# A change to a kernel

A Trainium2 kernel in Tile for eight cores. Each change is traced through the code before it is run; then its result is given, and at the end why.

## The reference

~~~python
import numpy as np
import jax
import jax.numpy as jnp
def _softmax(x, axis=-1):
    return jax.nn.softmax(x, axis=axis)
def _gelu(x):
    return jax.nn.gelu(x, approximate=True)
def _silu(x):
    return jax.nn.silu(x)
def _sigmoid(x):
    return jax.nn.sigmoid(x)
def _layernorm(x, axis=-1, eps=1e-05):
    m = jnp.mean(x, axis=axis, keepdims=True)
    v = jnp.var(x, axis=axis, keepdims=True)
    return (x - m) / jnp.sqrt(v + eps)
def _scatter_add(tgt, idx, src, axis=0):
    return tgt.at[idx].add(src)
def _segment_sum(src, seg, n):
    return jax.ops.segment_sum(src, seg, n)
kernel_name = 'mk_flamingo_gated_d1_seqx_r4_17a505'
def setup_float32(seed: int=0):
    np.random.seed(seed)
    _w = jnp.asarray
    def _rec_inputs():
        import jax
        import jax.numpy as jnp
        _rk = jax.random.key(0)
        x = 7.22e-05 + 1 * jax.random.normal(jax.random.fold_in(_rk, 1), (8, 112, 256), jnp.float32)
        _lenS = 112 - jax.random.randint(jax.random.fold_in(_rk, 7), (8,), 0, max(1, 112 // 4) + 1, jnp.int32)
        _lenS2 = 375 - jax.random.randint(jax.random.fold_in(_rk, 8), (8,), 0, max(1, 375 // 4) + 1, jnp.int32)
        _ctx_1024P = jax.random.normal(jax.random.fold_in(_rk, 11), (8, 16, 256), jnp.float32)
        _ctx_1024c = jax.random.dirichlet(jax.random.fold_in(_rk, 511), 0.3 * jnp.ones((16,), jnp.float32), (8, 375))
        _ctx_1024t = jnp.einsum('bsk,bkd->bsd', _ctx_1024c, _ctx_1024P)
        _ctx_1024t = _ctx_1024t * jax.lax.rsqrt(jnp.mean(jnp.square(_ctx_1024t)) + 1e-12) * 0.953939
        ctx_1024 = -4.77421e-07 + 0.031248 * (_ctx_1024t + 0.3 * jax.random.normal(jax.random.fold_in(_rk, 611), (8, 375, 256), jnp.float32))
        _g = jax.random.normal(jax.random.fold_in(_rk, 9001), (2, 1), jnp.float32)
        _g = jnp.sign(_g) * jnp.maximum(jnp.abs(_g), 1.0) + (_g == 0) * 1.0
        g_xattn = _g[0]
        g_ffn = _g[1]
        return (x, ctx_1024, g_xattn, g_ffn)
    x, ctx_1024, g_xattn, g_ffn = _rec_inputs()
    def _L0_xattn_setup():
        import jax, jax.numpy as jnp
        import numpy as np
        E, T, H, F = (8, 256, 256, 1024)
        key = jax.random.key(0)
        k1, k2, k3 = jax.random.split(key, 3)
        x = jax.random.normal(k1, (E, T, H), dtype=jnp.float32)
        w1 = jax.random.normal(k2, (E, F, H), dtype=jnp.float32) * (1.0 / np.sqrt(H))
        w2 = jax.random.normal(k3, (E, F, H), dtype=jnp.float32) * (1.0 / np.sqrt(F))
        return {'x': x, 'w1': w1, 'w2': w2}
    _L0_xattn_all = _L0_xattn_setup()
    _L0_xattn_in = {k: v for k, v in _L0_xattn_all.items() if k in ()}
    del _L0_xattn_all
    def _L0_ffn_setup():
        import jax, jax.numpy as jnp
        import numpy as np
        B, S, D, H, E = (4, 512, 256, 1024, 8)
        key = jax.random.key(0)
        ks = jax.random.split(key, 8)
        s_d = 1.0 / np.sqrt(D)
        s_h = 1.0 / np.sqrt(H)
        return {'x': jax.random.normal(ks[0], (B, S, D), dtype=jnp.float32), 'gate_w': jax.random.uniform(ks[1], (E, D), jnp.float32, -s_d, s_d), 'gate_b': jax.random.uniform(ks[2], (E,), jnp.float32, -s_d, s_d), 'w1': jax.random.uniform(ks[3], (E, H, D), jnp.float32, -s_d, s_d), 'b1': jax.random.uniform(ks[4], (E, H), jnp.float32, -s_d, s_d), 'w2': jax.random.uniform(ks[5], (E, D, H), jnp.float32, -s_h, s_h), 'b2': jax.random.uniform(ks[6], (E, D), jnp.float32, -s_h, s_h)}
    _L0_ffn_all = _L0_ffn_setup()
    _L0_ffn_in = {k: v for k, v in _L0_ffn_all.items() if k in ('gate_w', 'gate_b', 'w1', 'b1', 'w2', 'b2')}
    del _L0_ffn_all
    return {'x': x, 'ctx_1024': ctx_1024, 'g_xattn': g_xattn, 'g_ffn': g_ffn, 'L0_ffn_gate_w': _L0_ffn_in['gate_w'], 'L0_ffn_gate_b': _L0_ffn_in['gate_b'], 'L0_ffn_w1': _L0_ffn_in['w1'], 'L0_ffn_b1': _L0_ffn_in['b1'], 'L0_ffn_w2': _L0_ffn_in['w2'], 'L0_ffn_b2': _L0_ffn_in['b2']}
def reference_float32(x, ctx_1024, g_xattn, g_ffn, L0_ffn_gate_w, L0_ffn_gate_b, L0_ffn_w1, L0_ffn_b1, L0_ffn_w2, L0_ffn_b2):
    import jax
    import jax.numpy as jnp
    def _L0_xattn_ref(x, w1, w2):
        import jax, jax.numpy as jnp
        import numpy as np
        E, T, H, F = (8, 256, 256, 1024)
        h = jnp.einsum('eth,efh->etf', x, w1)
        g = jax.nn.gelu(h, approximate=True)
        out = jnp.einsum('etf,efh->eth', g, w2)
        return out
    def _L0_ffn_ref(x, gate_w, gate_b, w1, b1, w2, b2):
        import jax, jax.numpy as jnp
        import numpy as np
        B, S, D, H, E = (4, 512, 256, 1024, 8)
        b, s, d = x.shape
        xf = x.reshape(-1, d)
        logits = xf @ gate_w.T + gate_b
        top1 = jnp.argmax(logits, axis=-1)
        out = jnp.zeros_like(xf)
        n_experts = w1.shape[0]
        for e in range(n_experts):
            h = jax.nn.relu(xf @ w1[e].T + b1[e])
            y = h @ w2[e].T + b2[e]
            out = out + jnp.where((top1 == e)[:, None], y, jnp.zeros((), y.dtype))
        return out.reshape(b, s, d)
    x = x + jnp.tanh(g_xattn[0]) * _L0_xattn_ref(_layernorm(x, axis=-1), ctx_1024, ctx_1024)
    x = x + jnp.tanh(g_ffn[0]) * _L0_ffn_ref(_layernorm(x, axis=-1), L0_ffn_gate_w, L0_ffn_gate_b, L0_ffn_w1, L0_ffn_b1, L0_ffn_w2, L0_ffn_b2)
    return x
_drawn_inputs = setup_float32
def setup_float32(seed=0):
    import zlib
    import numpy as np
    out = dict(_drawn_inputs(seed))
    spreads = {}
    factors = {'L0_ffn_b1': 5.832, 'L0_ffn_b2': 4.603}
    for name, (base, spread) in spreads.items():
        noise = np.random.default_rng([zlib.crc32(name.encode()), seed]).standard_normal(out[name].shape)
        drawn = base * np.exp(spread * noise) if base else spread * noise
        out[name] = jnp.asarray(drawn.astype(out[name].dtype))
    for name, factor in factors.items():
        out[name] = (out[name] * factor).astype(out[name].dtype)
    return out
def setup_inputs():
    return {k: jnp.asarray(v).astype(jnp.bfloat16) for k, v in setup_float32(0).items()}
def reference(**inputs):
    out = reference_float32(**{k: v.astype(jnp.float32) for k, v in inputs.items()})
    return jax.tree.map(lambda v: v.astype(jnp.bfloat16), out)
~~~

## The kernel

This version passes the check below.

~~~python
from concourse import mybir
import concourse.bass as bass
AF = mybir.ActivationFunctionType
OP = mybir.AluOpType
AX = mybir.AxisListType
F32 = mybir.dt.float32
BF = mybir.dt.bfloat16
F16 = mybir.dt.float16
U32 = mybir.dt.uint32
GROUPS = [list(range(8))]
T, D, FC, H, E = 112, 256, 375, 1024, 8
SL = 16
EPS = 1e-5
def input_shard_spec():
    c = ("core_a", "core_b", "hbm")
    return {
        "x": (c, None, None),
        "ctx_1024": (c, None, None),
        "L0_ffn_w1": (c, None, None),
        "L0_ffn_b1": (c, None),
        "L0_ffn_w2": (c, None, None),
        "L0_ffn_b2": (c, None),
    }
def kernel(tc, ins, outs):
    nc = tc.nc
    V, A, P, PE = nc.vector, nc.scalar, nc.gpsimd, nc.tensor
    out = outs[0]
    NM = 3
    CAP = NM * SL
    with (
        tc.sbuf_pool(name="sb", bufs=1) as sb,
        tc.psum_pool(name="pt", bufs=2) as pt,
        tc.psum_pool(name="ps", bufs=1) as ps,
        tc.psum_pool(name="pb", bufs=4) as pb,
    ):
        x_sb = sb.tile([T, D], BF, name="x_sb")
        nc.sync.dma_start(out=x_sb[:], in_=ins["x"][0])
        ctx = sb.tile([125, 3, 264], BF, name="ctx")
        cv = ins["ctx_1024"][0].rearrange("(p c) d -> p c d", c=3)
        A.dma_start(out=ctx[0:112, :, 0:256], in_=cv[0:112])
        nc.sync.dma_start(out=ctx[112:125, :, 0:256], in_=cv[112:125])
        gw = sb.tile([E, D], BF, name="gw")
        nc.sync.dma_start(out=gw[:], in_=ins["L0_ffn_gate_w"][:, :])
        gg = sb.tile([128, 2], BF, name="gg")
        P.dma_start(out=gg[:, 0:1], in_=ins["g_xattn"][:].unsqueeze(0).to_broadcast([128, 1]))
        P.dma_start(out=gg[:, 1:2], in_=ins["g_ffn"][:].unsqueeze(0).to_broadcast([128, 1]))
        gb = sb.tile([T, E], BF, name="gb")
        P.dma_start(out=gb[:], in_=ins["L0_ffn_gate_b"][:].unsqueeze(0).to_broadcast([T, E]))
        w1 = sb.tile([128, 8, D], BF, name="w1")
        nc.sync.dma_start(out=w1[:], in_=ins["L0_ffn_w1"][0].rearrange("(c p) d -> p c d", p=128))
        w2 = sb.tile([128, 2, H], BF, name="w2")
        A.dma_start(out=w2[:], in_=ins["L0_ffn_w2"][0].rearrange("(k p) h -> p k h", p=128))
        b1r = sb.tile([8, 128], BF, name="b1r")
        nc.sync.dma_start(out=b1r[:], in_=ins["L0_ffn_b1"][0].rearrange("(c p) -> c p", p=128))
        b2r = sb.tile([1, D], BF, name="b2r")
        nc.sync.dma_start(out=b2r[:], in_=ins["L0_ffn_b2"][:, :])
        ident = sb.tile([128, 128], BF, name="ident")
        V.memset(ident[:], 0.0)
        P.affine_select(out=ident[:], in_=ident[:], compare_op=OP.not_equal, fill=1.0, base=0,
                        pattern=[[-1, 128]], channel_multiplier=1)
        ones = sb.tile([128, 128], BF, name="ones")
        V.memset(ones[:], 1.0)
        tri = sb.tile([T, T], BF, name="tri")
        P.affine_select(out=tri[:], in_=ones[0:T, 0:T], compare_op=OP.is_gt, fill=0.0, base=0,
                        pattern=[[1, T]], channel_multiplier=-1)
        io = sb.tile([T, NM, E, SL], F16, name="io")
        P.iota(io[:], pattern=[[SL, NM], [128, E], [1, SL]], base=0, channel_multiplier=0,
               allow_small_or_imprecise_dtypes=True)
        io8 = sb.tile([T, E], BF, name="io8")
        P.iota(io8[:], pattern=[[1, E]], base=0, channel_multiplier=0, allow_small_or_imprecise_dtypes=True)
        mhalf = sb.tile([T, 1], F32, name="mhalf")
        V.memset(mhalf[:], -0.5)
        tg = sb.tile([128, 2], F32, name="tg")
        A.activation(tg[:], gg[:], AF.Tanh)
        st1 = sb.tile([T, 6], F32, name="st1")
        V.bn_stats(st1[:], x_sb[:])
        mv1 = sb.tile([T, 2], F32, name="mv1")
        V.bn_aggr(mv1[:], st1[:])
        ve1 = sb.tile([T, 1], F32, name="ve1")
        V.tensor_scalar(ve1[:], mv1[:, 1:2], EPS, None, OP.add)
        rs1 = sb.tile([T, 1], F32, name="rs1")
        P.tensor_tensor(rs1[:], ve1[:], mhalf[:], OP.pow)
        z1 = sb.tile([T, D], BF, name="z1")
        V.tensor_scalar(z1[:], x_sb[:], mv1[:, 0:1], rs1[:], OP.subtract, OP.mult)
        ctxT = sb.tile([128, 2, 3, 125], BF, name="ctxT")
        tctx = pt.tile([128, 2, 3, 128], BF, name="tctx", tag="tp")
        for k in range(2):
            for c in range(3):
                PE.transpose(tctx[:, k, c, 0:125], ctx[:, c, k * 128 : k * 128 + 128], ident[0:125, 0:125])
        A.activation(ctxT[:, 0], tctx[:, 0, :, 0:125], AF.Copy)
        V.tensor_copy(ctxT[:, 1], tctx[:, 1, :, 0:125])
        z1T = sb.tile([128, 2, T], BF, name="z1T")
        tz = pt.tile([128, 2, T], BF, name="tz", tag="tp")
        for k in range(2):
            PE.transpose(tz[:, k, :], z1[:, k * 128 : k * 128 + 128], ident[0:T, 0:T])
        V.tensor_copy(z1T[:], tz[:])
        hp = pb.tile([125, 3, T], F32, name="hp", tag="b")
        for c in range(3):
            for k in range(2):
                PE.matmul(hp[:, c, :], ctxT[:, k, c, :], z1T[:, k, :], start=(k == 0), stop=(k == 1))
        g = sb.tile([125, 3, T], BF, name="g")
        A.activation(g[:], hp[:], AF.Gelu_apprx_tanh)
        xT = sb.tile([128, 2, T], BF, name="xT")
        tx = pt.tile([128, 2, T], BF, name="tx", tag="tp")
        for k in range(2):
            PE.transpose(tx[:, k, :], x_sb[:, k * 128 : k * 128 + 128], ident[0:T, 0:T])
        A.activation(xT[:], tx[:], AF.Copy)
        gwT = sb.tile([128, 2, E], BF, name="gwT")
        tgw = pt.tile([128, 2, E], BF, name="tgw", tag="tp")
        for k in range(2):
            PE.transpose(tgw[:, k, :], gw[:, k * 128 : k * 128 + 128], ident[0:E, 0:E])
        A.activation(gwT[:], tgw[:], AF.Copy)
        gsp = ps.tile([128, 5, E], F32, name="gsp", tag="s")
        for k in range(2):
            PE.matmul(gsp[0:T, 0, :], ones[:, 0:T], gwT[:, k, :], start=(k == 0), stop=(k == 1))
        for k in range(2):
            PE.matmul(gsp[0:T, 1, :], xT[:, k, :], gwT[:, k, :], start=(k == 0), stop=(k == 1))
        for c in range(3):
            for k in range(2):
                PE.matmul(gsp[0:125, 2 + c, :], ctxT[:, k, c, :], gwT[:, k, :], start=(k == 0), stop=(k == 1))
        A.activation(ctx[:, :, 256:264], gsp[0:125, 2:5, :], AF.Copy)
        gsn = sb.tile([T, E], F32, name="gsn")
        A.activation(gsn[:], gsp[0:T, 0, :], AF.Copy, scale=-1.0)
        xe = sb.tile([T, 264], F32, name="xe")
        A.activation(xe[:, 256:264], gsp[0:T, 1, :], AF.Copy)
        P.tensor_copy(xe[:, 0:256], x_sb[:])
        ap_ = pb.tile([T, 264], F32, name="ap_", tag="b")
        for c in range(3):
            PE.matmul(ap_[:], g[:, c, :], ctx[:, c, :], start=(c == 0), stop=(c == 2))
        xm = sb.tile([T, 264], F32, name="xm")
        V.scalar_tensor_tensor(xm[:], ap_[:], tg[0:T, 0:1], xe[:], OP.mult, OP.add)
        st2 = sb.tile([T, 6], F32, name="st2")
        V.bn_stats(st2[:], xm[:, 0:256])
        mv2 = sb.tile([T, 2], F32, name="mv2")
        V.bn_aggr(mv2[:], st2[:])
        ve2 = sb.tile([T, 1], F32, name="ve2")
        V.tensor_scalar(ve2[:], mv2[:, 1:2], EPS, None, OP.add)
        rs2 = sb.tile([T, 1], F32, name="rs2")
        P.tensor_tensor(rs2[:], ve2[:], mhalf[:], OP.pow)
        lc = sb.tile([T, E], F32, name="lc")
        V.scalar_tensor_tensor(lc[:], gsn[:], mv2[:, 0:1], xm[:, 256:264], OP.mult, OP.add)
        lg = sb.tile([T, E], F32, name="lg")
        V.scalar_tensor_tensor(lg[:], lc[:], rs2[:], gb[:], OP.mult, OP.add)
        z2 = sb.tile([T, D], BF, name="z2")
        V.tensor_scalar(z2[:], xm[:, 0:256], mv2[:, 0:1], rs2[:], OP.subtract, OP.mult)
        mx = sb.tile([T, 8], F32, name="mx")
        V.max(mx[:], lg[:])
        mi = sb.tile([T, 8], U32, name="mi")
        V.max_index(mi[:], mx[:], lg[:])
        ef = sb.tile([T, 1], F32, name="ef")
        V.tensor_copy(ef[:], mi[:, 0:1])
        oh = sb.tile([T, E], BF, name="oh")
        V.tensor_scalar(oh[:], io8[:], ef[:], None, OP.is_equal)
        pos = ps.tile([T, E], F32, name="pos", tag="s")
        PE.matmul(pos[:], tri[:], oh[:], start=True, stop=True)
        e128 = sb.tile([T, 1], F32, name="e128")
        V.tensor_scalar(e128[:], ef[:], 128.0, None, OP.mult)
        pj = sb.tile([T, E], F32, name="pj")
        pf = sb.tile([T, 1], F32, name="pf")
        V.scalar_tensor_tensor(pj[:], pos[:], 0.0, oh[:], OP.add, OP.mult, accum_out=pf[:])
        S = sb.tile([T, NM, E, SL], BF, name="S")
        V.tensor_scalar(S[:], io[:], pf[:], e128[:], OP.subtract, OP.is_equal)
        snd = sb.tile([128, E, 2, NM, SL], BF, name="snd")
        rcv = sb.tile([128, E, 2, NM, SL], BF, name="rcv")
        ysb = sb.tile([128, NM, D], BF, name="ysb")
        yr = sb.tile([128, NM, D], BF, name="yr")
        fin = sb.tile([T, D], BF, name="fin")
        every = sb.tile([T, 8, D], BF, name="every")
        for k in range(2):
            dp = pb.tile([128, NM, E, SL], F32, name="dp", tag="b")
            PE.matmul(dp[:], z2[:, k * 128 : k * 128 + 128], S[:], start=True, stop=True)
            if k == 0:
                A.activation(snd[:, :, 0].rearrange("p e m s -> p m e s"), dp[:], AF.Copy)
            else:
                V.tensor_copy(snd[:, :, 1].rearrange("p e m s -> p m e s"), dp[:])
        with tc.collective(replica_groups=GROUPS, shared_outs=[rcv[:], yr[:], every[:]], sems=NM + 2) as cc:
            inc = cc.remote_dma_broadcast_einops(rcv[:], snd[:], remote_sem=cc.sems[0], rearrange="R p S k m f -> S p R k m f")
            cc.wait_inc(cc.sems[0], inc, acquire=[rcv[:]])
            w1T = sb.tile([128, 2, H], BF, name="w1T")
            for k in range(2):
                tw = pt.tile([128, 8, 128], BF, name="tw", tag="tp")
                for c in range(8):
                    PE.transpose(tw[:, c, :], w1[:, c, k * 128 : k * 128 + 128], ident[:])
                for j in range(2):
                    (A.copy if j == 0 else V.tensor_copy)(w1T[:, k, j * 512 : j * 512 + 512], tw[:, 4 * j : 4 * j + 4, :])
            w2T = sb.tile([128, 8, D], BF, name="w2T")
            for q in range(2):
                tw = pt.tile([128, 4, D], BF, name="tw", tag="tp")
                for c in range(4):
                    for k in range(2):
                        cc_ = q * 4 + c
                        PE.transpose(tw[:, c, k * 128 : k * 128 + 128], w2[:, k, cc_ * 128 : cc_ * 128 + 128], ident[:])
                for j in range(2):
                    (A.copy if j == 0 else V.tensor_copy)(w2T[:, q * 4 + 2 * j : q * 4 + 2 * j + 2, :], tw[:, 2 * j : 2 * j + 2, :])
            b1T = sb.tile([128, 8], F32, name="b1T")
            tb = pt.tile([128, 8], BF, name="tb", tag="tp")
            PE.transpose(tb[:], b1r[:], ident[0:8, 0:8])
            A.copy(b1T[:], tb[:])
            ST = sb.tile([128, NM, T], BF, name="ST")
            tst = pt.tile([128, NM, T], BF, name="tst", tag="tp")
            for m in range(NM):
                PE.transpose(tst[:, m, :], S[:, m], ident[0:T, 0:T])
            A.copy(ST[:], tst[:])
            hT = sb.tile([128, 8, NM, E, SL], BF, name="hT")
            for c in range(8):
                fp = pb.tile([128, NM, E, SL], F32, name="fp", tag="b")
                for k in range(2):
                    PE.matmul(fp[:], w1T[:, k, c * 128 : c * 128 + 128], rcv[:, :, k].rearrange("p r m s -> p m r s"), start=(k == 0), stop=(k == 1))
                if c % 2 == 0:
                    A.activation(hT[:, c], fp[:], AF.Relu, bias=b1T[:, c : c + 1])
                else:
                    V.tensor_scalar(hT[:, c], fp[:], b1T[:, c : c + 1], 0.0, OP.add, OP.max)
            for m in range(NM):
                yp = pb.tile([128, D], F32, name="yp", tag="b")
                for c in range(8):
                    PE.matmul(yp[:], hT[:, c, m], w2T[:, c, :], start=(c == 0), stop=False)
                PE.matmul(yp[:], ones[0:1, 0:128], b2r[:], start=False, stop=True)
                if m % 2 == 0:
                    V.tensor_scalar(ysb[:, m, :], yp[:], tg[:, 1:2], None, OP.mult)
                else:
                    A.activation(ysb[:, m, :], yp[:], AF.Copy, scale=tg[:, 1:2])
                inc = cc.remote_dma_broadcast_einops(yr[:, m, :], ysb[:, m, :], remote_sem=cc.sems[1 + m],
                                                     rearrange="R (S a) d -> S (R a) d")
                cc.wait_inc(cc.sems[1 + m], inc, acquire=[yr[:, m, :]])
            op_ = pb.tile([T, D], F32, name="op_", tag="b")
            for m in range(NM):
                PE.matmul(op_[:], ST[:, m, :], yr[:, m, :], start=(m == 0), stop=(m == NM - 1))
            V.tensor_tensor(fin[:], op_[:], xm[:, 0:256], OP.add)
            inc = cc.remote_dma_broadcast_einops(every[:], fin[:], remote_sem=cc.sems[NM + 1], repeat="R p f -> S p R f")
            cc.wait_inc(cc.sems[NM + 1], inc, acquire=[every[:]])
        nc.sync.dma_start(out=out[:].rearrange("r p f -> p r f"), in_=every[:])
~~~

## The check

Each version is built for the chip and then run in the instruction-level simulator with its race detector on. The run must end, and the outputs must be finite and agree with the reference within bounds. A version can fail by a data race, a semaphore race, a deadlock, NaN or inf, wrong values, a read of memory that it has not written, or a refusal by the build. The simulator fills memory that was never written with NaN and refuses most reads of bytes that still belong to an earlier tile. Tile gives a tile its slot at its first write; tiles of one tag take their slots in the order in which the code first writes them, while other ready work may be reordered; a deadlock over slots is found when the kernel is built. The race detector takes semaphore waits and drains, with what follows from them, as order. Queue order serves between TensorE's matmuls and transposes, except in the row-tile case below; on another engine it does not order a compute instruction's write after an earlier compute instruction's read, whatever the distance. It also counts as data races, when nothing orders them, two engines on one PSUM bank and 32-partition quadrant, reads included; two matmuls from different row tiles of one tiling mode into one bank and quadrant; and two Pool instructions in which different Q7 cores both read or both write the same 16 partitions, the cores being counted from each operand's start partition. A wait on an engine's compute instruction covers its earlier compute instructions. Most reads of SBUF or PSUM bytes last written under another tensor's name are refused, padding included.

## Change 1, to the kernel above

~~~diff
--- before.py
+++ after.py
@@ -6,11 +6,12 @@
 F32 = mybir.dt.float32
 BF = mybir.dt.bfloat16
 F16 = mybir.dt.float16
-U32 = mybir.dt.uint32
 GROUPS = [list(range(8))]
-T, D, FC, H, E = 112, 256, 375, 1024, 8
+T, D, H, E = 112, 256, 1024, 8
 SL = 16
+NM = 3
 EPS = 1e-5
+BIG = 4096
 def input_shard_spec():
     c = ("core_a", "core_b", "hbm")
     return {
@@ -25,81 +26,89 @@
     nc = tc.nc
     V, A, P, PE = nc.vector, nc.scalar, nc.gpsimd, nc.tensor
     out = outs[0]
-    NM = 3
-    CAP = NM * SL
+    PIECES = [(0, 1), (1, 3)]
     with (
         tc.sbuf_pool(name="sb", bufs=1) as sb,
         tc.psum_pool(name="pt", bufs=2) as pt,
-        tc.psum_pool(name="ps", bufs=1) as ps,
-        tc.psum_pool(name="pb", bufs=4) as pb,
+        tc.psum_pool(name="px", bufs=1) as px,
+        tc.psum_pool(name="pb", bufs=3) as pb,
     ):
         x_sb = sb.tile([T, D], BF, name="x_sb")
         nc.sync.dma_start(out=x_sb[:], in_=ins["x"][0])
-        ctx = sb.tile([125, 3, 264], BF, name="ctx")
+        ctx = sb.tile([125, 3, D], BF, name="ctx")
         cv = ins["ctx_1024"][0].rearrange("(p c) d -> p c d", c=3)
-        A.dma_start(out=ctx[0:112, :, 0:256], in_=cv[0:112])
-        nc.sync.dma_start(out=ctx[112:125, :, 0:256], in_=cv[112:125])
+        A.dma_start(out=ctx[0:112], in_=cv[0:112])
+        nc.sync.dma_start(out=ctx[112:125], in_=cv[112:125])
         gw = sb.tile([E, D], BF, name="gw")
         nc.sync.dma_start(out=gw[:], in_=ins["L0_ffn_gate_w"][:, :])
         gg = sb.tile([128, 2], BF, name="gg")
-        P.dma_start(out=gg[:, 0:1], in_=ins["g_xattn"][:].unsqueeze(0).to_broadcast([128, 1]))
-        P.dma_start(out=gg[:, 1:2], in_=ins["g_ffn"][:].unsqueeze(0).to_broadcast([128, 1]))
+        A.dma_start(out=gg[:, 0:1], in_=ins["g_xattn"][:].unsqueeze(0).to_broadcast([128, 1]))
+        A.dma_start(out=gg[:, 1:2], in_=ins["g_ffn"][:].unsqueeze(0).to_broadcast([128, 1]))
         gb = sb.tile([T, E], BF, name="gb")
-        P.dma_start(out=gb[:], in_=ins["L0_ffn_gate_b"][:].unsqueeze(0).to_broadcast([T, E]))
+        nc.sync.dma_start(out=gb[:], in_=ins["L0_ffn_gate_b"][:].unsqueeze(0).to_broadcast([T, E]))
         w1 = sb.tile([128, 8, D], BF, name="w1")
         nc.sync.dma_start(out=w1[:], in_=ins["L0_ffn_w1"][0].rearrange("(c p) d -> p c d", p=128))
-        w2 = sb.tile([128, 2, H], BF, name="w2")
-        A.dma_start(out=w2[:], in_=ins["L0_ffn_w2"][0].rearrange("(k p) h -> p k h", p=128))
         b1r = sb.tile([8, 128], BF, name="b1r")
         nc.sync.dma_start(out=b1r[:], in_=ins["L0_ffn_b1"][0].rearrange("(c p) -> c p", p=128))
         b2r = sb.tile([1, D], BF, name="b2r")
         nc.sync.dma_start(out=b2r[:], in_=ins["L0_ffn_b2"][:, :])
-        ident = sb.tile([128, 128], BF, name="ident")
-        V.memset(ident[:], 0.0)
-        P.affine_select(out=ident[:], in_=ident[:], compare_op=OP.not_equal, fill=1.0, base=0,
-                        pattern=[[-1, 128]], channel_multiplier=1)
+        w2 = sb.tile([128, 2, H], BF, name="w2")
+        nc.sync.dma_start(out=w2[:], in_=ins["L0_ffn_w2"][0].rearrange("(k p) h -> p k h", p=128))
         ones = sb.tile([128, 128], BF, name="ones")
         V.memset(ones[:], 1.0)
+        warm = sb.tile([128, 1], F32, name="warm")
+        A.activation(warm[:], ones[:, 0:1], AF.Gelu_apprx_tanh)
+        ident = sb.tile([128, 128], BF, name="ident")
+        P.affine_select(out=ident[:], in_=ones[:], compare_op=OP.is_equal, fill=0.0, base=0,
+                        pattern=[[-1, 128]], channel_multiplier=1)
+        st1 = sb.tile([T, 9], F32, name="st1")
+        V.memset(st1[:, 6:8], 0.0)
+        V.memset(st1[:, 8:9], EPS * D)
+        st2 = sb.tile([T, 9], F32, name="st2")
+        V.memset(st2[:, 6:8], 0.0)
+        V.memset(st2[:, 8:9], EPS * D)
+        mhalf = sb.tile([T, 1], F32, name="mhalf")
+        V.memset(mhalf[:], -0.5)
+        y = [px.tile([128, 512], F32, name=f"y{h}") for h in range(2)]
+        V.bn_stats(st1[:, 0:6], x_sb[:])
+        mv1 = sb.tile([T, 2], F32, name="mv1")
+        V.bn_aggr(mv1[:], st1[:])
+        rs1 = sb.tile([T, 1], F32, name="rs1")
+        P.tensor_tensor(rs1[:], mv1[:, 1:2], mhalf[:], OP.pow)
+        z1 = sb.tile([T, D], BF, name="z1")
+        V.tensor_scalar(z1[:], x_sb[:], mv1[:, 0:1], rs1[:], OP.subtract, OP.mult)
+        tg = sb.tile([128, 2], F32, name="tg")
+        ctxT = sb.tile([128, 2, 3, 125], BF, name="ctxT")
+        for k in range(2):
+            tctx = pt.tile([128, 3, 128], BF, name="tctx", tag="tp")
+            for c in range(3):
+                PE.transpose(tctx[:, c, 0:125], ctx[:, c, k * 128 : k * 128 + 128], ident[0:125, 0:125])
+            if k == 0:
+                A.activation(ctxT[:, 0], tctx[:, :, 0:125], AF.Copy)
+            else:
+                V.tensor_copy(ctxT[:, 1], tctx[:, :, 0:125])
+        A.activation(tg[:], gg[:], AF.Tanh)
+        z1T = sb.tile([128, 2, T], BF, name="z1T")
+        tz = pt.tile([128, 2, T], BF, name="tz", tag="tp")
+        for k in range(2):
+            PE.transpose(tz[:, k, :], z1[:, k * 128 : k * 128 + 128], ident[0:T, 0:T])
+        V.tensor_copy(z1T[:], tz[:])
+        g = sb.tile([125, 3, T], BF, name="g")
+        for c in range(3):
+            hp = pb.tile([125, T], F32, name="hp", tag="b")
+            for k in range(2):
+                PE.matmul(hp[:], ctxT[:, k, c, :], z1T[:, k, :], start=(k == 0), stop=(k == 1))
+            A.activation(g[:, c, :], hp[:], AF.Gelu_apprx_tanh)
         tri = sb.tile([T, T], BF, name="tri")
         P.affine_select(out=tri[:], in_=ones[0:T, 0:T], compare_op=OP.is_gt, fill=0.0, base=0,
                         pattern=[[1, T]], channel_multiplier=-1)
+        P.affine_select(out=tri[:], in_=tri[:], compare_op=OP.not_equal, fill=float(-BIG), base=0,
+                        pattern=[[1, T]], channel_multiplier=-1)
+        erow = sb.tile([1, E], BF, name="erow")
+        P.iota(erow[:], pattern=[[128, E]], base=BIG, channel_multiplier=0, allow_small_or_imprecise_dtypes=True)
         io = sb.tile([T, NM, E, SL], F16, name="io")
         P.iota(io[:], pattern=[[SL, NM], [128, E], [1, SL]], base=0, channel_multiplier=0,
                allow_small_or_imprecise_dtypes=True)
-        io8 = sb.tile([T, E], BF, name="io8")
-        P.iota(io8[:], pattern=[[1, E]], base=0, channel_multiplier=0, allow_small_or_imprecise_dtypes=True)
-        mhalf = sb.tile([T, 1], F32, name="mhalf")
-        V.memset(mhalf[:], -0.5)
-        tg = sb.tile([128, 2], F32, name="tg")
-        A.activation(tg[:], gg[:], AF.Tanh)
-        st1 = sb.tile([T, 6], F32, name="st1")
-        V.bn_stats(st1[:], x_sb[:])
-        mv1 = sb.tile([T, 2], F32, name="mv1")
-        V.bn_aggr(mv1[:], st1[:])
-        ve1 = sb.tile([T, 1], F32, name="ve1")
-        V.tensor_scalar(ve1[:], mv1[:, 1:2], EPS, None, OP.add)
-        rs1 = sb.tile([T, 1], F32, name="rs1")
-        P.tensor_tensor(rs1[:], ve1[:], mhalf[:], OP.pow)
-        z1 = sb.tile([T, D], BF, name="z1")
-        V.tensor_scalar(z1[:], x_sb[:], mv1[:, 0:1], rs1[:], OP.subtract, OP.mult)
-        ctxT = sb.tile([128, 2, 3, 125], BF, name="ctxT")
-        tctx = pt.tile([128, 2, 3, 128], BF, name="tctx", tag="tp")
-        for k in range(2):
-            for c in range(3):
-                PE.transpose(tctx[:, k, c, 0:125], ctx[:, c, k * 128 : k * 128 + 128], ident[0:125, 0:125])
-        A.activation(ctxT[:, 0], tctx[:, 0, :, 0:125], AF.Copy)
-        V.tensor_copy(ctxT[:, 1], tctx[:, 1, :, 0:125])
-        z1T = sb.tile([128, 2, T], BF, name="z1T")
-        tz = pt.tile([128, 2, T], BF, name="tz", tag="tp")
-        for k in range(2):
-            PE.transpose(tz[:, k, :], z1[:, k * 128 : k * 128 + 128], ident[0:T, 0:T])
-        V.tensor_copy(z1T[:], tz[:])
-        hp = pb.tile([125, 3, T], F32, name="hp", tag="b")
-        for c in range(3):
-            for k in range(2):
-                PE.matmul(hp[:, c, :], ctxT[:, k, c, :], z1T[:, k, :], start=(k == 0), stop=(k == 1))
-        g = sb.tile([125, 3, T], BF, name="g")
-        A.activation(g[:], hp[:], AF.Gelu_apprx_tanh)
         xT = sb.tile([128, 2, T], BF, name="xT")
         tx = pt.tile([128, 2, T], BF, name="tx", tag="tp")
         for k in range(2):
@@ -110,72 +119,71 @@
         for k in range(2):
             PE.transpose(tgw[:, k, :], gw[:, k * 128 : k * 128 + 128], ident[0:E, 0:E])
         A.activation(gwT[:], tgw[:], AF.Copy)
-        gsp = ps.tile([128, 5, E], F32, name="gsp", tag="s")
+        cs = sb.tile([125, 3, 264], BF, name="cs")
+        P.tensor_scalar(cs[:, :, 0:D], ctx[:], tg[0:125, 0:1], None, OP.mult)
+        gsp = pb.tile([128, 4, E], F32, name="gsp", tag="b")
         for k in range(2):
             PE.matmul(gsp[0:T, 0, :], ones[:, 0:T], gwT[:, k, :], start=(k == 0), stop=(k == 1))
-        for k in range(2):
-            PE.matmul(gsp[0:T, 1, :], xT[:, k, :], gwT[:, k, :], start=(k == 0), stop=(k == 1))
         for c in range(3):
             for k in range(2):
-                PE.matmul(gsp[0:125, 2 + c, :], ctxT[:, k, c, :], gwT[:, k, :], start=(k == 0), stop=(k == 1))
-        A.activation(ctx[:, :, 256:264], gsp[0:125, 2:5, :], AF.Copy)
+                PE.matmul(gsp[0:125, 1 + c, :], ctxT[:, k, c, :], gwT[:, k, :], start=(k == 0), stop=(k == 1))
+        A.activation(cs[:, :, D:264], gsp[0:125, 1:4, :], AF.Copy, scale=tg[0:125, 0:1])
         gsn = sb.tile([T, E], F32, name="gsn")
         A.activation(gsn[:], gsp[0:T, 0, :], AF.Copy, scale=-1.0)
-        xe = sb.tile([T, 264], F32, name="xe")
-        A.activation(xe[:, 256:264], gsp[0:T, 1, :], AF.Copy)
-        P.tensor_copy(xe[:, 0:256], x_sb[:])
-        ap_ = pb.tile([T, 264], F32, name="ap_", tag="b")
+        xm = px.tile([T, 264], F32, name="xm")
+        PE.matmul(xm[:, 0:D], ident[0:T, 0:T], x_sb[:], start=True, stop=False, skip_group_check=True)
+        for k in range(2):
+            PE.matmul(xm[:, D:264], xT[:, k, :], gwT[:, k, :], start=(k == 0), stop=False, skip_group_check=True)
         for c in range(3):
-            PE.matmul(ap_[:], g[:, c, :], ctx[:, c, :], start=(c == 0), stop=(c == 2))
-        xm = sb.tile([T, 264], F32, name="xm")
-        V.scalar_tensor_tensor(xm[:], ap_[:], tg[0:T, 0:1], xe[:], OP.mult, OP.add)
-        st2 = sb.tile([T, 6], F32, name="st2")
-        V.bn_stats(st2[:], xm[:, 0:256])
+            PE.matmul(xm[:], g[:, c, :], cs[:, c, :], start=False, stop=(c == 2), skip_group_check=True)
+        V.bn_stats(st2[:, 0:6], xm[:, 0:D])
         mv2 = sb.tile([T, 2], F32, name="mv2")
         V.bn_aggr(mv2[:], st2[:])
-        ve2 = sb.tile([T, 1], F32, name="ve2")
-        V.tensor_scalar(ve2[:], mv2[:, 1:2], EPS, None, OP.add)
         rs2 = sb.tile([T, 1], F32, name="rs2")
-        P.tensor_tensor(rs2[:], ve2[:], mhalf[:], OP.pow)
+        P.tensor_tensor(rs2[:], mv2[:, 1:2], mhalf[:], OP.pow)
         lc = sb.tile([T, E], F32, name="lc")
-        V.scalar_tensor_tensor(lc[:], gsn[:], mv2[:, 0:1], xm[:, 256:264], OP.mult, OP.add)
+        V.scalar_tensor_tensor(lc[:], gsn[:], mv2[:, 0:1], xm[:, D:264], OP.mult, OP.add)
         lg = sb.tile([T, E], F32, name="lg")
         V.scalar_tensor_tensor(lg[:], lc[:], rs2[:], gb[:], OP.mult, OP.add)
+        mx = sb.tile([T, 1], F32, name="mx")
+        V.tensor_reduce(mx[:], lg[:], AX.X, OP.max)
+        oh = sb.tile([T, E], BF, name="oh")
+        V.tensor_scalar(oh[:], lg[:], mx[:], None, OP.is_equal)
+        nm2 = sb.tile([T, 1], F32, name="nm2")
+        V.tensor_scalar(nm2[:], mv2[:, 0:1], rs2[:], -1.0, OP.mult, OP.mult)
         z2 = sb.tile([T, D], BF, name="z2")
-        V.tensor_scalar(z2[:], xm[:, 0:256], mv2[:, 0:1], rs2[:], OP.subtract, OP.mult)
-        mx = sb.tile([T, 8], F32, name="mx")
-        V.max(mx[:], lg[:])
-        mi = sb.tile([T, 8], U32, name="mi")
-        V.max_index(mi[:], mx[:], lg[:])
-        ef = sb.tile([T, 1], F32, name="ef")
-        V.tensor_copy(ef[:], mi[:, 0:1])
-        oh = sb.tile([T, E], BF, name="oh")
-        V.tensor_scalar(oh[:], io8[:], ef[:], None, OP.is_equal)
-        pos = ps.tile([T, E], F32, name="pos", tag="s")
-        PE.matmul(pos[:], tri[:], oh[:], start=True, stop=True)
-        e128 = sb.tile([T, 1], F32, name="e128")
-        V.tensor_scalar(e128[:], ef[:], 128.0, None, OP.mult)
-        pj = sb.tile([T, E], F32, name="pj")
-        pf = sb.tile([T, 1], F32, name="pf")
-        V.scalar_tensor_tensor(pj[:], pos[:], 0.0, oh[:], OP.add, OP.mult, accum_out=pf[:])
+        A.activation(z2[:], xm[:, 0:D], AF.Identity, bias=nm2[:], scale=rs2[:])
+        pos = pb.tile([T, E], F32, name="pos", tag="b")
+        PE.matmul(pos[:], ones[0:1, 0:T], erow[:], start=True, stop=False)
+        PE.matmul(pos[:], tri[:], oh[:], start=False, stop=True)
+        tgt = sb.tile([T, 1], F32, name="tgt")
+        V.tensor_reduce(tgt[:], pos[:], AX.X, OP.min)
         S = sb.tile([T, NM, E, SL], BF, name="S")
-        V.tensor_scalar(S[:], io[:], pf[:], e128[:], OP.subtract, OP.is_equal)
-        snd = sb.tile([128, E, 2, NM, SL], BF, name="snd")
-        rcv = sb.tile([128, E, 2, NM, SL], BF, name="rcv")
-        ysb = sb.tile([128, NM, D], BF, name="ysb")
-        yr = sb.tile([128, NM, D], BF, name="yr")
-        fin = sb.tile([T, D], BF, name="fin")
-        every = sb.tile([T, 8, D], BF, name="every")
-        for k in range(2):
-            dp = pb.tile([128, NM, E, SL], F32, name="dp", tag="b")
-            PE.matmul(dp[:], z2[:, k * 128 : k * 128 + 128], S[:], start=True, stop=True)
-            if k == 0:
-                A.activation(snd[:, :, 0].rearrange("p e m s -> p m e s"), dp[:], AF.Copy)
-            else:
-                V.tensor_copy(snd[:, :, 1].rearrange("p e m s -> p m e s"), dp[:])
-        with tc.collective(replica_groups=GROUPS, shared_outs=[rcv[:], yr[:], every[:]], sems=NM + 2) as cc:
-            inc = cc.remote_dma_broadcast_einops(rcv[:], snd[:], remote_sem=cc.sems[0], rearrange="R p S k m f -> S p R k m f")
-            cc.wait_inc(cc.sems[0], inc, acquire=[rcv[:]])
+        snd, rcv = [], []
+        for i, (a, b) in enumerate(PIECES):
+            n = b - a
+            V.tensor_scalar(S[:, a:b], io[:, a:b], tgt[:], None, OP.is_equal)
+            dp = pb.tile([128, 2, n, E, SL], F32, name=f"dp{i}", tag="b")
+            s_ = sb.tile([128, E, 2, n, SL], BF, name=f"snd{i}")
+            rcv.append(sb.tile([128, E, 2, n, SL], BF, name=f"rcv{i}"))
+            snd.append(s_)
+            for k in range(2):
+                PE.matmul(dp[:, k], z2[:, k * 128 : k * 128 + 128], S[:, a:b], start=True, stop=True)
+            for k in range(2):
+                o = s_[:, :, k].rearrange("p e m s -> p m e s")
+                if k == 0:
+                    A.activation(o, dp[:, k], AF.Copy)
+                else:
+                    V.tensor_copy(o, dp[:, k])
+        ysb = [sb.tile([128, NM, 128], BF, name=f"ysb{h}") for h in range(2)]
+        yr = [sb.tile([128, NM, 128], BF, name=f"yr{h}") for h in range(2)]
+        fin = [sb.tile([T, 128], BF, name=f"fin{h}") for h in range(2)]
+        every = [sb.tile([T, 8, 128], BF, name=f"every{h}") for h in range(2)]
+        with tc.collective(replica_groups=GROUPS, shared_outs=[t[:] for t in rcv + yr + every], sems=6) as cc:
+            for i in range(2):
+                inc = cc.remote_dma_broadcast_einops(rcv[i][:], snd[i][:], remote_sem=cc.sems[i],
+                                                     rearrange="R p S k m f -> S p R k m f")
+                cc.wait_inc(cc.sems[i], inc, acquire=[rcv[i][:]])
             w1T = sb.tile([128, 2, H], BF, name="w1T")
             for k in range(2):
                 tw = pt.tile([128, 8, 128], BF, name="tw", tag="tp")
@@ -183,49 +191,57 @@
                     PE.transpose(tw[:, c, :], w1[:, c, k * 128 : k * 128 + 128], ident[:])
                 for j in range(2):
                     (A.copy if j == 0 else V.tensor_copy)(w1T[:, k, j * 512 : j * 512 + 512], tw[:, 4 * j : 4 * j + 4, :])
+            b1T = sb.tile([128, 8], F32, name="b1T")
+            tb = pt.tile([128, 8], BF, name="tb", tag="tp")
+            PE.transpose(tb[:], b1r[:], ident[0:8, 0:8])
+            A.copy(b1T[:], tb[:])
             w2T = sb.tile([128, 8, D], BF, name="w2T")
             for q in range(2):
                 tw = pt.tile([128, 4, D], BF, name="tw", tag="tp")
                 for c in range(4):
                     for k in range(2):
-                        cc_ = q * 4 + c
-                        PE.transpose(tw[:, c, k * 128 : k * 128 + 128], w2[:, k, cc_ * 128 : cc_ * 128 + 128], ident[:])
+                        o = (q * 4 + c) * 128
+                        PE.transpose(tw[:, c, k * 128 : k * 128 + 128], w2[:, k, o : o + 128], ident[:])
                 for j in range(2):
                     (A.copy if j == 0 else V.tensor_copy)(w2T[:, q * 4 + 2 * j : q * 4 + 2 * j + 2, :], tw[:, 2 * j : 2 * j + 2, :])
-            b1T = sb.tile([128, 8], F32, name="b1T")
-            tb = pt.tile([128, 8], BF, name="tb", tag="tp")
-            PE.transpose(tb[:], b1r[:], ident[0:8, 0:8])
-            A.copy(b1T[:], tb[:])
             ST = sb.tile([128, NM, T], BF, name="ST")
             tst = pt.tile([128, NM, T], BF, name="tst", tag="tp")
             for m in range(NM):
                 PE.transpose(tst[:, m, :], S[:, m], ident[0:T, 0:T])
             A.copy(ST[:], tst[:])
-            hT = sb.tile([128, 8, NM, E, SL], BF, name="hT")
-            for c in range(8):
-                fp = pb.tile([128, NM, E, SL], F32, name="fp", tag="b")
-                for k in range(2):
-                    PE.matmul(fp[:], w1T[:, k, c * 128 : c * 128 + 128], rcv[:, :, k].rearrange("p r m s -> p m r s"), start=(k == 0), stop=(k == 1))
-                if c % 2 == 0:
-                    A.activation(hT[:, c], fp[:], AF.Relu, bias=b1T[:, c : c + 1])
-                else:
-                    V.tensor_scalar(hT[:, c], fp[:], b1T[:, c : c + 1], 0.0, OP.add, OP.max)
-            for m in range(NM):
-                yp = pb.tile([128, D], F32, name="yp", tag="b")
+            for h in range(2):
+                PE.matmul(y[h][:, 0 : NM * 128].rearrange("p (m d) -> p m d", m=NM), ones[0:1, :],
+                          b2r[:, h * 128 : h * 128 + 128].unsqueeze(1).to_broadcast([1, NM, 128]),
+                          start=True, stop=False, skip_group_check=True)
+            hT = sb.tile([128, 8, NM * 128], BF, name="hT")
+            for i, (a, b) in enumerate(PIECES):
+                n = b - a
                 for c in range(8):
-                    PE.matmul(yp[:], hT[:, c, m], w2T[:, c, :], start=(c == 0), stop=False)
-                PE.matmul(yp[:], ones[0:1, 0:128], b2r[:], start=False, stop=True)
-                if m % 2 == 0:
-                    V.tensor_scalar(ysb[:, m, :], yp[:], tg[:, 1:2], None, OP.mult)
-                else:
-                    A.activation(ysb[:, m, :], yp[:], AF.Copy, scale=tg[:, 1:2])
-                inc = cc.remote_dma_broadcast_einops(yr[:, m, :], ysb[:, m, :], remote_sem=cc.sems[1 + m],
-                                                     rearrange="R (S a) d -> S (R a) d")
-                cc.wait_inc(cc.sems[1 + m], inc, acquire=[yr[:, m, :]])
-            op_ = pb.tile([T, D], F32, name="op_", tag="b")
-            for m in range(NM):
-                PE.matmul(op_[:], ST[:, m, :], yr[:, m, :], start=(m == 0), stop=(m == NM - 1))
-            V.tensor_tensor(fin[:], op_[:], xm[:, 0:256], OP.add)
-            inc = cc.remote_dma_broadcast_einops(every[:], fin[:], remote_sem=cc.sems[NM + 1], repeat="R p f -> S p R f")
-            cc.wait_inc(cc.sems[NM + 1], inc, acquire=[every[:]])
-        nc.sync.dma_start(out=out[:].rearrange("r p f -> p r f"), in_=every[:])
+                    fp = pb.tile([128, n, E, SL], F32, name=f"fp{i}", tag="b")
+                    for k in range(2):
+                        PE.matmul(fp[:], w1T[:, k, c * 128 : c * 128 + 128], rcv[i][:, :, k].rearrange("p r m s -> p m r s"),
+                                  start=(k == 0), stop=(k == 1))
+                    o = hT[:, c, a * 128 : b * 128]
+                    if c % 2 == 0:
+                        A.activation(o, fp[:], AF.Relu, bias=b1T[:, c : c + 1])
+                    else:
+                        V.tensor_scalar(o, fp[:], b1T[:, c : c + 1], 0.0, OP.add, OP.max)
+            for h in range(2):
+                for m in range(NM):
+                    for c in range(8):
+                        PE.matmul(y[h][:, m * 128 : m * 128 + 128], hT[:, c, m * 128 : m * 128 + 128],
+                                  w2T[:, c, h * 128 : h * 128 + 128], start=False, stop=(c == 7), skip_group_check=True)
+                A.activation(ysb[h][:, 0:2], y[h][:, 0:256], AF.Copy, scale=tg[:, 1:2])
+                V.tensor_scalar(ysb[h][:, 2:3], y[h][:, 256:384], tg[:, 1:2], None, OP.mult)
+                inc = cc.remote_dma_broadcast_einops(yr[h][:], ysb[h][:], remote_sem=cc.sems[2 + h],
+                                                     rearrange="R (S a) m d -> S (R a) m d")
+                cc.wait_inc(cc.sems[2 + h], inc, acquire=[yr[h][:]])
+            for h in range(2):
+                for m in range(NM):
+                    PE.matmul(xm[:, h * 128 : h * 128 + 128], ST[:, m, :], yr[h][:, m, :], start=False, stop=(m == NM - 1),
+                              skip_group_check=True)
+                A.copy(fin[h][:], xm[:, h * 128 : h * 128 + 128])
+                inc = cc.remote_dma_broadcast_einops(every[h][:], fin[h][:], remote_sem=cc.sems[4 + h], repeat="R p f -> S p R f")
+                cc.wait_inc(cc.sems[4 + h], inc, acquire=[every[h][:]])
+        for h in range(2):
+            nc.sync.dma_start(out=out[:, :, h * 128 : h * 128 + 128].rearrange("r p f -> p r f"), in_=every[h][:])
~~~

### Trace

1. The diff, hunk by hunk.
 - Constants: `FC`, `U32` and `CAP` go; `NM` becomes global; `BIG = 4096` arrives.
 - Pools: `ps` becomes `px` (bufs 1, tiles `y0`, `y1`, `xm`); `pb` drops from 4 to 3 buffers.
 - Loads: `ctx` narrows to 256 columns; queues change; `w2` is loaded later.
 - Setup: `ident` comes from `ones`; a `warm` activation is added; `st1` and `st2` gain three columns; the `ve1`/`ve2` adds go.
 - Attention: `tctx` is split per k, and `hp` per c.
 - Routing tables: `tri` gets a diagonal of -4096; `erow` replaces `io8`.
 - Residual: `cs` holds gated ctx; `xm` becomes a PSUM accumulator and replaces `ap_`, `xe` and the SBUF `xm`.
 - Routing: `max_index` goes; `oh` comes from equality with the maximum, `tgt` from a min-reduce.
 - Exchange: `snd`/`rcv` in two pieces, `yr`, `every` in halves, six semaphores.
 - FFN: bias is seeded into `y0`/`y1`; the final combine accumulates into `xm`.

2. PSUM space. `pt` takes 2 banks, `px` takes 3 (`y0` and `y1` at 2048 B, `xm` at 264*4 = 1056 B padded to a bank), and `pb` takes 3. That is 8 of 8. Largest `tag="b"` tile: `dp1`, 2*2*8*16*4 = 2048 B, one bank. `tw` is 8*128*2 = 2048 B. It fits.

3. Does the eps trick hold? `st1[:, 6:8]` is 0 (count and mean) and `st1[:, 8:9]` is `EPS * D`. The two groups of `bn_stats` hold 128 elements each. If the third field is the sum of squared deviations, the aggregate is (M2 + 256*1e-5)/256 = var + 1e-5, and a zero count leaves the mean alone. The Trainium skill does not give this field layout. All nine columns are written before `V.bn_aggr` reads them.

4. Routing arithmetic. `pos` starts as 4096 + 128e, through `ones[0:1, 0:T]` and `erow`; these multiples of 128 below 8192 are exact in bf16. `tri` then adds the number of earlier tokens on e and subtracts 4096 for the own expert. Own entry: 128e + rank, at most 896 + 111. Others are at least 4096. The min is therefore 128e + rank, matching `io`, whose largest value 32 + 896 + 15 = 943 is exact in fp16. A rank of 48 or more matches nothing, as in the old capacity. The K=1 and K=112 matmuls both start at partition 0, so no second row-tile position is involved. This closes.

5. Now the accumulator `xm`, in TensorE order. First:
 `PE.matmul(xm[:, 0:D], ident[0:T, 0:T], x_sb[:], start=True, stop=False, ...)`
 It writes x into columns 0..255 on partitions 0..111, which touch all four quadrants, and sets the bits there.
 Next, for k in 0, 1:
 `PE.matmul(xm[:, D:264], xT[:, k, :], gwT[:, k, :], start=(k == 0), stop=False, ...)`
 The k=0 trip has start=True, and its output is columns 256..263 of the same tile, bytes 1024..1055 of the same 2 KiB bank. Does that start reach beyond its eight columns? The Trainium skill's PSUM page says that such a first matmul clears the written-bits of the whole bank on every quadrant it writes, leaving the data, and that the next matmul without the flag overwrites wherever a bit is clear.

6. Following the bits. After k=0: columns 0..255 hold x with bits clear; columns 256..263 hold half of the router logits with bits set. After k=1: columns 256..263 are complete. Then:
 `PE.matmul(xm[:], g[:, c, :], cs[:, c, :], start=False, stop=(c == 2), ...)`
 At c=0, columns 0..255 have clear bits, so g0^T cs0 replaces x; columns 256..263 add. At c=1 and c=2 every column adds. The result is `xm[:, 0:256]` = gated attention without x, while `xm[:, 256:264]` is right.

7. Could anything rescue x? Both starts lie in one tile, hence one bank. Nothing between the k=0 start and c=0 writes columns 0..255 again. `skip_group_check=True` stands on all these calls, so by its name the group check is switched off here. If the scheduler placed the ident matmul after the k pair, its own start would clear the bits of columns 256..263 instead, and c=0 would overwrite the x part of the logits; again values are lost. No removed line of the old code is missed here: it kept x in `xe` in SBUF and added it on VectorE.

8. Consequences. `V.bn_stats(st2[:, 0:6], xm[:, 0:D])` measures attention alone. `lc` mixes logits containing x with a mean lacking it, `z2` normalises the wrong rows, and routing changes. At the end `PE.matmul(xm[:, h * 128 : ...], ST[:, m, :], yr[h][:, m, :], start=False, ...)` adds the FFN onto an `xm` without x, so `fin` lacks a residual of about unit spread. The values stay finite: the variance carries the eps term and every read byte has been written.

9. Does `y` share the fault? Its bias matmul has start=True over all columns 0..383 at once, in its own bank, and every later one has start=False, so each adds to the bias. The `gsp` and `dp` groups each finish before the next start in their bank, and nothing accumulates onto them afterwards. Those are sound.

10. Remaining places. `dp[:, 0]` on ScalarE and `dp[:, 1]` on VectorE share a bank, and z2's ScalarE read of `xm` shares one with VectorE reads; dependencies tracked per bank order them. The Pool operands `cs`, `ctx`, `tri` and `erow` are all in SBUF and start at partition 0, so the cores agree on partitions. `cs` columns 0..255 come from Pool and 256..263 from ScalarE before `PE.matmul(xm[:], ...)`. Semaphores: indices 0..1 for `rcv`, 2..3 for `yr`, 4..5 for `every`, six in all, one broadcast call and one wait each. In `pb`, `hp`, `gsp`, `pos`, `dp` and `fp` are each read by instructions that need no later tile of that tag, so three slots turn over.

11. Weighing. No race, cycle or unwritten read shows in the printed lines. The second start inside the bank of `xm` acts on every schedule and drops x from the residual stream (or from the logits under the reverse order), with no error raised. The forecast is finite outputs far from the reference.

Verdict before the run: it gives wrong values (chance of passing: 4 in 100).

### Result

The version gave wrong values.

~~~text
AssertionError: relative error 7.196027e-01 > 2e-2
assert 0.7196026863713274 < 0.02
~~~

## Why change 1 failed

Another version passed the same check. Against the failing version:

~~~diff
--- before.py
+++ after.py
@@ -33,8 +33,10 @@
         tc.psum_pool(name="px", bufs=1) as px,
         tc.psum_pool(name="pb", bufs=3) as pb,
     ):
-        x_sb = sb.tile([T, D], BF, name="x_sb")
-        nc.sync.dma_start(out=x_sb[:], in_=ins["x"][0])
+        xz = sb.tile([T, 264], BF, name="xz")
+        V.memset(xz[:, D:264], 0.0)
+        x_sb = xz[:, 0:D]
+        nc.sync.dma_start(out=x_sb, in_=ins["x"][0])
         ctx = sb.tile([125, 3, D], BF, name="ctx")
         cv = ins["ctx_1024"][0].rearrange("(p c) d -> p c d", c=3)
         A.dma_start(out=ctx[0:112], in_=cv[0:112])
@@ -70,13 +72,13 @@
         mhalf = sb.tile([T, 1], F32, name="mhalf")
         V.memset(mhalf[:], -0.5)
         y = [px.tile([128, 512], F32, name=f"y{h}") for h in range(2)]
-        V.bn_stats(st1[:, 0:6], x_sb[:])
+        V.bn_stats(st1[:, 0:6], x_sb)
         mv1 = sb.tile([T, 2], F32, name="mv1")
         V.bn_aggr(mv1[:], st1[:])
         rs1 = sb.tile([T, 1], F32, name="rs1")
         P.tensor_tensor(rs1[:], mv1[:, 1:2], mhalf[:], OP.pow)
         z1 = sb.tile([T, D], BF, name="z1")
-        V.tensor_scalar(z1[:], x_sb[:], mv1[:, 0:1], rs1[:], OP.subtract, OP.mult)
+        V.tensor_scalar(z1[:], x_sb, mv1[:, 0:1], rs1[:], OP.subtract, OP.mult)
         tg = sb.tile([128, 2], F32, name="tg")
         ctxT = sb.tile([128, 2, 3, 125], BF, name="ctxT")
         for k in range(2):
@@ -131,9 +133,9 @@
         gsn = sb.tile([T, E], F32, name="gsn")
         A.activation(gsn[:], gsp[0:T, 0, :], AF.Copy, scale=-1.0)
         xm = px.tile([T, 264], F32, name="xm")
-        PE.matmul(xm[:, 0:D], ident[0:T, 0:T], x_sb[:], start=True, stop=False, skip_group_check=True)
-        for k in range(2):
-            PE.matmul(xm[:, D:264], xT[:, k, :], gwT[:, k, :], start=(k == 0), stop=False, skip_group_check=True)
+        PE.matmul(xm[:], ident[0:T, 0:T], xz[:], start=True, stop=False, skip_group_check=True)
+        for k in range(2):
+            PE.matmul(xm[:, D:264], xT[:, k, :], gwT[:, k, :], start=False, stop=False, skip_group_check=True)
         for c in range(3):
             PE.matmul(xm[:], g[:, c, :], cs[:, c, :], start=False, stop=(c == 2), skip_group_check=True)
         V.bn_stats(st2[:, 0:6], xm[:, 0:D])
~~~

The cause is the second `start=True` in the PSUM bank of `xm`. `PE.matmul(xm[:, 0:D], ident[0:T, 0:T], x_sb[:], start=True, ...)` puts x into columns 0..255 and sets their written-bits. Then `PE.matmul(xm[:, D:264], xT[:, k, :], gwT[:, k, :], start=(k == 0), ...)` at k=0 starts again in the same 2 KiB bank (the tile is 264*4 = 1056 B) on the same four quadrants.

The deciding rule is in the Trainium skill's PSUM page: a starting matmul clears the bits, not the data, of the whole bank on the quadrants it writes, and a later matmul without start overwrites where the bit is clear. So the c=0 matmul of `g` and `cs` into `xm[:]` replaces x. The statistics, `z2` and the final residual lose x; the logit columns 256..263 keep their x part, but `lc` and `lg` combine them with a mean and a scale taken without x. The message gives a finite relative error of 7.196027e-01 and names no instruction; the repair below removes this start and passes.

The repair widens the ident matmul to `xm[:]` with `xz`, whose last eight columns are zeroed, and gives the k pair `start=False`. One start covers all 264 columns and everything later adds. That cures the fault. A chip would be harmed too (not run): the page reports this clearing as measured on trn2, with no error raised.

The trace in hindsight. The forecast was right. Steps 5 and 6 decided it: the k=0 start clears columns 0..255 and the c=0 trip overwrites x. Recounted: 1056 B for `xm`, 8 banks in all, 2048 B for `dp1`, largest slot 32 + 896 + 15 = 943, own routing entry at most 896 + 111. Step 3 rested on a guess ("If the third field is the sum of squared deviations"); the passing version keeps those `st1` lines, so the check accepts them. Step 10's points about shared banks, semaphores and the three `pb` slots are settled for the simulator by the same pass. Step 7's reverse order was hypothetical and was not needed.

To carry over. When several accumulations are merged into one PSUM tile, list every start=True that falls in the same bank and quadrants: a later start on other columns makes the next non-start matmul overwrite a partial sum that was meant to grow.
